# A change to a kernel

A Trainium2 kernel in raw Bass. Each change is traced through the code before it is run; then its result is given, and at the end why.

## The inputs

From the reference program:

~~~python
kernel_name = 'mk_decoder_postln_d2_seqx_r4_4818c7'
~~~

The reference program's inputs, by name, type and shape:

~~~text
x: float32 [32, 128, 256]
ctx_1024: float32 [32, 128, 256]
L0_attn_Wg: float32 [256, 256]
L0_attn_bg: float32 [256]
L0_attn_Wv: float32 [256, 256]
L0_attn_bv: float32 [256]
L0_attn_Wo: float32 [256, 256]
L0_attn_bo: float32 [256]
L0_xattn_Wq: float32 [256, 256]
L0_xattn_bq: float32 [256]
L0_xattn_Wk: float32 [256, 256]
L0_xattn_bk: float32 [256]
L0_xattn_Wv: float32 [256, 256]
L0_xattn_bv: float32 [256]
L0_xattn_Wo: float32 [256, 256]
L0_xattn_bo: float32 [256]
L0_ffn_w_int8: int32 [256, 256]
L0_ffn_weight_scale: float32 []
L0_ffn_bias: float32 [256]
L1_attn_ln_w: float32 [256]
L1_attn_ln_b: float32 [256]
L1_attn_v_w: float32 [512, 256]
L1_attn_v_b: float32 [512]
L1_attn_mx_w: float32 [1152, 256]
L1_attn_mx_b: float32 [1152]
L1_attn_h_w: float32 [256, 512]
L1_attn_h_b: float32 [256]
L1_attn_qk_gamma: float32 [2, 128]
L1_attn_qk_beta: float32 [2, 128]
L1_attn_ema_delta: float32 [256, 16, 1]
L1_attn_ema_alpha: float32 [256, 16, 1]
L1_attn_ema_beta: float32 [256, 16, 1]
L1_attn_ema_gamma: float32 [256, 16]
L1_attn_ema_omega: float32 [256]
L1_attn_rb_alpha: float32 [1, 128]
L1_attn_rb_beta: float32 [1, 128]
L1_xattn_Wq: float32 [1024, 256]
L1_xattn_bq: float32 [1024]
L1_xattn_Wk: float32 [1024, 256]
L1_xattn_bk: float32 [1024]
L1_xattn_Wv: float32 [1024, 256]
L1_xattn_bv: float32 [1024]
L1_xattn_Wo: float32 [256, 1024]
L1_xattn_bo: float32 [256]
L1_ffn_router_w: float32 [8, 256]
L1_ffn_w1: float32 [8, 256, 1024]
L1_ffn_w2: float32 [8, 1024, 256]
~~~

## The kernel

This version passes the check below. Parts that the changes do not touch are left out, as marked.

~~~python
import math
from contextlib import ExitStack
import numpy as np
import concourse.bass as bass
from concourse import mybir
F32 = mybir.dt.float32
BF16 = mybir.dt.bfloat16
I32 = mybir.dt.int32
U32 = mybir.dt.uint32
ALU = mybir.AluOpType
ACT = mybir.ActivationFunctionType
AX = mybir.AxisListType
P = 128
B, S, D = 32, 128, 256
TILES = B * S // P
H = 16
HALF = H // 2
HD = D // H
# ... lines 19 to 38 left out
def item_done(eng, sem, n, inc=1):
    eng.wait_ge(sem, (n + 1) * inc)
def slot_free(eng, sem, n, depth, inc=1):
    if type(n) is int and n < depth:
        return
    eng.wait_ge(sem, (n + (1 - depth)) * inc)
# ... lines 45 to 77 left out
class LoadedAhead:
    G, W = 4, 64
    def __init__(self, kit, inputs):
        self.inputs = inputs
        C = H * self.W // P
# ... lines 83 to 90 left out
        self.l1_w_q, self.l1_w_o = part(0, 2, H * self.W), part(8 * D, C, D)
# ... lines 92 to 115 left out
def l0_attn(nc, x_in, xt_in, wgv, bgv, bvc, wo, bo, ema, gamma, omega, toep, ah, x_out, xs, xo, zero, zeroed):
    with ExitStack() as stack:
        kit = Kit(nc, stack, "l0a")
        gv = kit.sb("gv", [P, TILES, D])
        rn = kit.sb("rn", [P, TILES, H])
        lno = kit.sb("lno", [P, TILES, H])
        ln = kit.sb("ln", [P, TILES, H])
        ident, identb = ah.ident, ah.identb
        lpad, rpad = kit.sb("lpad", [P, 2, H, 32]), kit.sb("rpad", [P, 2, H, 32])
# ... lines 125 to 127 left out
        n2 = kit.sb("n2", [P, TILES, H])
# ... lines 129 to 132 left out
class NormRoots:
# ... lines 134 to 143 left out
    def sum_squares(self, dve, p):
        item_done(dve, self.squared, p)
        dve.tensor_reduce(self.n2[:, 2 * p:2 * p + 2, :].rearrange("p t h -> p (t h)"),
                          self.sq[:, p % 2, :, :].rearrange("p t (h d) -> p (t h) d", h=H), AX.X, ALU.add).then_inc(self.summed, 1)
# ... lines 148 to 168 left out
def l0_attn_project(nc, xt_in, xt, wgv, bgv, ema, gamma, omega, gv, norms, ident, identb, lpad, rpad, kp):
    NP = TILES // 2
    FIRSTS = [0, 1, 2, 4, 8, 12, 16, 20, 24, 28]
    with ExitStack() as stack:
# ... lines 173 to 197 left out
        with nc.Block() as block:
# ... lines 199 to 229 left out
            def _(act):
# ... lines 231 to 238 left out
                def exponentials():
                    act.wait_ge(arg_done, 1)
                    act.activation(ex[:, :, :, :], arg[:, :, :, :], ACT.Exp).then_inc(exp_done, 1)
                sigmoids()
                logarithms()
                exponentials()
# ... lines 245 to 305 left out
def l0_attn_heads(nc, x_in, xt, wgv, bgv, bvc, gv, norms, ident, lpad, rpad, kp, wo, bo, toep, ah, x_out, xs, xo, zero, zeroed):
    G = 4
    VR, XR = 4, 5
    LAST = norms.NC - 1
    rn, lno, ln = norms.rn, norms.lno, norms.ln
    with ExitStack() as stack:
# ... lines 312 to 316 left out
        w_o = kit.sb("w_o", [P, 2, D])
# ... lines 318 to 328 left out
        ot = kit.sb("ot", [P, 2, 2, P])
        x, xb = kit.sb("x", [P, XR, D]), kit.sb("xb", [P, 2, D])
# ... lines 331 to 337 left out
        ps_e = [kit.ps(f"ps_e{i}", [P, 4, P]) for i in range(2)]
        ps_a = [kit.ps(f"ps_a{u}", [P, 4, P]) for u in range(2)]
        names = ("w_loaded", "va_zeroed", "set", "blank", "parted", "v_ready", "v_copied", "l_padded", "r_padded", "transposed", "ops_copied",
                 "scored", "tanh_done", "corr_done", "causal", "bv_spread", "bv_multiplied", "bo_done", "rows_summed", "denom_done", "inv_done", "inv_summed",
                 "suminv_done", "fit_done", "weighted0", "weighted1", "exped", "masked", "e_transposed", "et_copied",
                 "applied", "inverted", "divided", "multiplied", "x_biased", "residual_done", "stats_done", "mv_done", "ln_step", "ln_done", "normed")
        (w_loaded, va_zeroed, set_, blank, parted, v_ready, v_copied, l_padded, r_padded, transposed, ops_copied,
         scored, tanh_done, corr_done, causal, bv_spread, bv_multiplied, bo_done, rows_summed, denom_done, inv_done, inv_summed,
         suminv_done, fit_done, weighted0, weighted1, exped, masked, e_transposed, et_copied,
         applied, inverted, divided, multiplied, x_biased, residual_done, stats_done, mv_done, ln_step, ln_done, normed) = (kit.sem(n) for n in names)
# ... lines 348 to 350 left out
        def walk(steps):
            for s in range(-2, TILES + 8):
                for lag, g in steps:
                    if 0 <= s - lag < TILES:
                        g(s - lag)
# ... lines 356 to 359 left out
        with nc.Block() as block:
            @block.gpsimd
            def _(pool):
# ... lines 363 to 391 left out
                def bias_x(n):
# ... lines 393 to 395 left out
                    slot_free(pool, residual_done, n, 2)
                    pool.tensor_tensor(xb[:, n % 2, :], x[:, n % XR, :], b_o[:, :], ALU.add).then_inc(x_biased, 1)
# ... lines 398 to 407 left out
                walk([(1, weigh_odd), (-2, pads), (0, lambda n: mask_c(n, 1)), (1, lambda n: mask_e(n, 0)), (1, lambda n: mask_e(n, 1)),
                      (2, bias_x), (3, last_of_group(roots)), (-1, lambda n: mask_c(n, 0))])
            @block.sync
            def _(sp):
                sp.dma_start(w_v[:, :, :], wgv.rearrange("(k p) n -> p k n", p=P)[:, :, D:2 * D]).then_inc(w_loaded, 16)
                sp.dma_start(b_v[:, :], bvc).then_inc(w_loaded, 16)
                sp.dma_start(w_o[:, :, :], wo.rearrange("(k p) n -> p k n", p=P)).then_inc(w_loaded, 16)
# ... lines 415 to 433 left out
                def load_ahead(n):
                    if n == 20:
                        ah.load_l0(sp)
                    elif n == 24:
# ... lines 438 to 448 left out
            def _(dve):
                dve.memset(va[:, :, :, 1, :], 0.0).then_inc(va_zeroed, 1)
                norms.sum_squares(dve, TILES // 2 - 1)
                norms.invert(dve, LAST)
                norms.halve(dve, LAST, norms.NC)
                def fold_bias():
                    dve.wait_ge(bv_multiplied, 1)
# ... lines 456 to 461 stand in the diff
                    if u:
                        slot_free(dve, weighted1, n, 2)
                    dve.scalar_tensor_tensor(out=c[:, n % 2, u, :, :].rearrange("p (r g) k -> p r g k", g=2),
                                             in0=f[:, u, :, :].rearrange("p (r g) k -> p r g k", g=2),
                                             scalar=1.0, in1=ps_s[:, :, :, 0, :], op0=ALU.add, op1=ALU.mult).then_inc(corr_done, 1)
                def weigh_even(n):
                    item_done(dve, fit_done, n)
                    slot_free(dve, exped, n, 1, 2)
                    dve.tensor_tensor(wt[:, 0, :, :], c[:, n % 2, 0, :, :], spread(small(3)[:, 0:HALF], P), ALU.mult).then_inc(weighted0, 1)
                def row_sums(n):
                    item_done(dve, causal, 2 * n + 1)
                    dve.tensor_reduce(st[:, n % 2, 0, :, :], c[:, n % 2, :, :, :], AX.X, ALU.add).then_inc(rows_summed, 1)
# ... lines 474 to 479 stand in the diff
                    dve.reciprocal(flat(st[:, n % 2, 1, :, :]), small(1)).then_inc(inv_done, 1)
                def fitness(n):
                    item_done(dve, inv_summed, n)
                    dve.reciprocal(small(2), small(0)).then_inc(suminv_done, 1)
                    item_done(dve, suminv_done, n)
# ... lines 485 to 489 left out
                def divide(n):
                    item_done(dve, applied, n)
                    slot_free(dve, divided, n, 2)
                    dve.reciprocal(rd[:, n % 2, :, :], ps_e[0][:, 2:4, :]).then_inc(inverted, 1)
                    item_done(dve, inverted, n)
                    slot_free(dve, multiplied, n, 2)
                    dve.tensor_tensor(ot[:, n % 2, :, :], ps_e[0][:, 0:2, :], rd[:, n % 2, :, :], ALU.mult).then_inc(divided, 1)
                def residual(n):
                    g, t = n // G, n % G
# ... lines 499 to 513 stand in the diff
                def multiply_bias():
                    pe.wait_ge(w_loaded, 64)
                    pe.wait_ge(bv_spread, 1)
                    for k in range(2):
                        last = pe.matmul(ps_e[1][:, 0:2, :].rearrange("p a b -> p (a b)"), bvs[:, k, :], w_o[:, k, :], start=k == 0, stop=k == 1)
                    last.then_inc(bv_multiplied, 1)
                def project_v(n):
                    if n == 0:
                        multiply_bias()
                    item_done(pe, ops_copied, n, 2)
                    slot_free(pe, v_copied, n, 1)
                    for k in range(2):
                        last = pe.matmul(ps_a[1][:, 2:4, :].rearrange("p a b -> p (a b)"), xt[:, n, k, :], w_v[:, k, :],
                                         start=k == 0, stop=k == 1)
                    last.then_inc(v_ready, 1)
                def transposes(n):
                    item_done(pe, l_padded, n)
                    item_done(pe, r_padded, n)
                    for u in range(2):
                        slot_free(pe, ops_copied, 2 * n + u, 2)
                        if u == 0:
                            slot_free(pe, weighted0, n, 2)
                        else:
                            slot_free(pe, v_copied, n, 1)
                        for g in range(2):
                            at = slice(HALF * u + 4 * g, HALF * u + 4 * g + 4)
                            pe.transpose(ps_a[u][:, g, :], lpad[:, n % 2, at, :].rearrange("p r d -> p (r d)"), ident[:, :])
                            last = pe.transpose(ps_a[u][:, 2 + g, :], rpad[:, n % 2, at, :].rearrange("p r d -> p (r d)"), ident[:, :])
                        last.then_inc(transposed, 1)
                def score(n, u):
                    i = 2 * n + u
                    item_done(pe, ops_copied, i)
                    slot_free(pe, corr_done, i, 1)
                    for g in range(2):
                        for q in range(4):
                            pe.matmul(ps_s[:, q, g, 0, :], ops[32 * q:32 * q + HD, n % 2, u, g, :],
                                      ops[32 * q:32 * q + HD, n % 2, u, g, :], start=True, stop=True)
                    for g in range(2):
                        for q in range(4):
                            last = pe.matmul(ps_s[:, q, g, 1, :], ops[32 * q:32 * q + 32, n % 2, u, g, :],
                                             ops[32 * q:32 * q + 32, n % 2, u, 2 + g, :], start=True, stop=True)
# ... lines 555 to 560 stand in the diff
                def transpose_e(n, j):
                    i = 4 * n + j
                    item_done(pe, masked, 2 * n + j // 2)
                    if j == 0:
# ... lines 565 to 572 stand in the diff
                        last = pe.transpose(ps_e[j % 2][:, h, :], e[:, n % 2, j // 2, 4 * (j % 2) + h, :], ident[:, :])
                    last.then_inc(e_transposed, 1)
                def apply(n):
                    if n == 0:
                        pe.wait_ge(parted, 2)
                        pe.wait_ge(va_zeroed, 1)
                    item_done(pe, v_copied, n)
                    item_done(pe, et_copied, n, 4)
                    for u in range(2):
                        for odd in range(2):
                            for j in range(4):
                                g, q = j // 2, 2 * (j % 2) + odd
                                pe.matmul(ps_e[0][32 * j:32 * j + 32, u, :],
                                                 va[:, n % VR, 4 * u + j, odd:odd + 2, :].rearrange("p a d -> p (a d)"),
                                                 et[:, u, 2 * q + g, :], start=odd == 0, stop=odd == 1)
                        for odd in range(2):
                            for j in range(4):
                                g, q = j // 2, 2 * (j % 2) + odd
                                last = pe.matmul(ps_e[0][32 * j:32 * j + 32, 2 + u, :], on3[:, odd:odd + 2, :].rearrange("p a d -> p (a d)"),
                                                 et[:, u, 2 * q + g, :], start=odd == 0, stop=odd == 1)
                    last.then_inc(applied, 1)
                def multiply(n):
# ... lines 595 to 606 stand in the diff
                norms.roots(act, LAST, norms.NC)
                act.wait_ge(w_loaded, 64)
                act.activation(bvs[:, :, :], b_v[:, :].unsqueeze(2).to_broadcast([P, 2, P]), ACT.Copy).then_inc(bv_spread, 1)
                def copy_v(n):
                    if n == 0:
# ... lines 612 to 614 left out
                    act.activation(va[:, n % VR, :, 0:3:2, :], ps_a[1][:, 2:4, :].rearrange("p a b -> p (a b)").rearrange("p (j a d) -> p j a d", a=2, d=HD),
                                   ACT.Copy).then_inc(v_copied, 1)
                def copy_ops(n):
                    for u in range(2):
# ... lines 619 to 621 left out
                        act.activation(ops[:, n % 2, u, :, :], ps_a[u][:, :, :], ACT.Copy).then_inc(ops_copied, 1)
                def guard(n, u):
                    i = 2 * n + u
                    item_done(act, scored, i)
                    slot_free(act, corr_done, i, 2)
                    act.activation(f[:, u, :, :].rearrange("p (r g) k -> p r g k", g=2), ps_s[:, :, :, 1, :], ACT.Tanh, scale=0.5).then_inc(tanh_done, 1)
                def exponentials(n, u):
                    i = 2 * n + u
# ... lines 630 to 638 stand in the diff
                    g, t = n // G, n % G
                    item_done(act, ln_done, g)
# ... lines 641 to 647 stand in the diff
    NG, GP, PAIRS = TILES // G, G * P, H // 2
    with ExitStack() as stack:
        kit = Kit(nc, stack, "l0x")
        ident, identb = ah.ident, ah.identb
        band = kit.sb("band", [P, 4, P])
        bandb = kit.sb("bandb", [P, 4, P], BF16)
        w_q, w_k, w_v, w_o = ah.l0_w
# ... lines 655 to 659 left out
        xb = kit.sb("xb", [P, 2, G, D])
# ... lines 661 to 669 left out
        ot = kit.sb("ot", [P, 2, 2, P])
# ... lines 671 to 677 left out
        ps_e = [kit.ps(f"ps_e{i}", [P, 4, P]) for i in range(2)]
        ps_p = [kit.ps(f"ps_p{i}", [P, GP]) for i in range(2)]
        kv.share_banks(ps_p)
        names = ("band_set", "band_cut", "band_ready", "biases_loaded", "va_zeroed", "set",
                 "bkp_done", "xt_ready", "xt_copied", "q_projected", "k_projected", "v_projected", "q_biased", "k_biased", "v_biased",
                 "scored", "maxed", "shifted", "exped", "summed", "inverted", "e_scaled", "e_transposed", "et_copied", "applied",
                 "ot_copied", "multiplied", "x_biased", "residual_done", "stats_done", "mv_done", "ln_step", "ln_done", "normed")
        (band_set, band_cut, band_ready, biases_loaded, va_zeroed, set_,
         bkp_done, xt_ready, xt_copied, q_projected, k_projected, v_projected, q_biased, k_biased, v_biased,
         scored, maxed, shifted, exped, summed, inverted, e_scaled, e_transposed, et_copied, applied,
         ot_copied, multiplied, x_biased, residual_done, stats_done, mv_done, ln_step, ln_done, normed) = (kit.sem(n) for n in names)
# ... lines 689 to 707 left out
        def walk(steps):
            for s in range(-G, TILES + 8):
                for lag, count, f in steps:
                    if 0 <= s - lag < count:
                        f(s - lag)
        def at_part(i, f):
            return (i - G, TILES, lambda n: f(n // G) if n % G == 0 else None)
        with nc.Block() as block:
            @block.gpsimd
            def _(pool):
# ... lines 718 to 729 left out
                def bias_x(g):
                    x_ready(pool, g)
                    slot_free(pool, residual_done, g, 2, G)
                    pool.tensor_tensor(xb[:, g % 2, :, :], x_group(g), b_o[:, :].unsqueeze(1).to_broadcast([P, G, D]),
# ... lines 734 to 750 left out
                walk([(1, TILES, scale_e), at_part(5, bias_x), (G + 3, TILES, lambda n: roots(n // G) if n % G == 0 else None)])
# ... lines 752 to 779 left out
            def _(pe):
# ... lines 781 to 802 left out
                def project_v(g):
# ... lines 804 to 810 left out
                def score(n):
                    g, t = n // G, n % G
                    if n == 0:
                        pe.wait_ge(band_ready, 1)
                    item_done(pe, k_biased, g, 4)
                    for u in range(2):
                        slot_free(pe, shifted, 2 * n + u, 2)
                        for c in range(2):
                            for q in range(2):
                                at = slice(32 * (2 * u + q), 32 * (2 * u + q) + 32)
                                pe.matmul(ps_s[u][:, q, 2 * c:2 * c + 2, :], qt[at, g % 2, c, t * P:(t + 1) * P],
                                          kt[at, g % 2, c, :, t * P:(t + 1) * P], start=c == 0, stop=False)
                        for q in range(2):
                            for lo in range(2):
                                rows64, keys64 = slice(64 * lo, 64 * lo + 64), slice(64 - 64 * lo, 128 - 64 * lo)
                                last = pe.matmul(ps_s[u][rows64, q, :, keys64], identb[rows64, rows64], bandb[rows64, :, keys64],
                                                 start=False, stop=True)
                        last.then_inc(scored, 1)
                def transpose_e(n):
                    for j in range(4):
                        item_done(pe, e_scaled, 2 * n + j // 2)
                        if j == 0:
                            slot_free(pe, ot_copied, n, 1)
                        elif j == 1:
                            slot_free(pe, residual_done, n, 2)
                        else:
                            pe.wait_ge(et_copied, 4 * n + j - 1)
                        for i in range(4):
                            last = pe.transpose(ps_e[j % 2][:, i, :], e[:, n % 2, j // 2, 4 * (j % 2) + i, :], ident[:, :])
                        last.then_inc(e_transposed, 1)
                def apply(n):
                    item_done(pe, et_copied, n, 4)
                    item_done(pe, v_biased, n // G, G)
                    for c in range(2):
                        for odd in range(2):
                            for j in range(4):
                                last = pe.matmul(ps_e[0][32 * j:32 * j + 32, c, :],
# ... lines 848 to 850 left out
                def multiply(n):
                    item_done(pe, ot_copied, n)
                    if n + 1 < TILES:
                        pe.wait_ge(et_copied, 4 * (n + 1) + 4)
                    else:
                        slot_free(pe, residual_done, n, 1)
                    for c in range(2):
                        last = pe.matmul(ps_e[1][:, 0:2, :].rearrange("p a b -> p (a b)"), ot[:, n % 2, c, :], w_o[:, c, :],
                                         start=c == 0, stop=c == 1)
                    last.then_inc(multiplied, 1)
# ... lines 861 to 864 left out
                walk([(0, TILES, score), (2, TILES, transpose_e), at_part(0, transposes), at_part(1, project_q), at_part(2, project_k),
                      at_part(3, project_v), (2, TILES, apply), (3, TILES, multiply), (TILES + 1, L0X_LAST, early)])
            @block.scalar
            def _(act):
# ... lines 869 to 888 left out
                def exponentials(n):
                    slot_free(act, e_transposed, n, 2, 4)
                    for u in range(2):
                        item_done(act, shifted, 2 * n + u)
                        act.activation(e[:, n % 2, u, :, :], sx[:, u, :, :], ACT.Exp, scale=HD ** -0.5).then_inc(exped, 1)
                def copy_et(n):
                    slot_free(act, applied, n, 1)
                    for j in range(4):
                        item_done(act, e_transposed, 4 * n + j)
                        act.activation(et[:, j, :, :], ps_e[j % 2][:, :, :], ACT.Copy).then_inc(et_copied, 1)
                def copy_ot(n):
                    item_done(act, applied, n)
                    slot_free(act, multiplied, n, 2)
                    act.activation(ot[:, n % 2, :, :], ps_e[0][:, 0:2, :], ACT.Copy).then_inc(ot_copied, 1)
                def normalise(n):
# ... lines 904 to 908 left out
                walk([(2, TILES, copy_et), at_part(0, copy_xt), at_part(1, bias_q), at_part(2, bias_k), (0, TILES, exponentials),
                      (2, TILES, copy_ot), (8, TILES, normalise), (TILES + 1, 2, lambda n: kv.keep(act, n, n + 1)),
                      (TILES + 5, L0X_LAST - 2, lambda n: kv.keep(act, n + 2, n + 3))])
            @block.vector
            def _(dve):
# ... lines 914 to 944 left out
                def residual(n):
                    g, t = n // G, n % G
                    item_done(dve, multiplied, n)
                    item_done(dve, x_biased, g)
                    slot_free(dve, normed, n, 2 * G)
                    dve.tensor_tensor(r[:, g % 2, t, :], ps_e[1][:, 0:2, :].rearrange("p a b -> p (a b)"), xb[:, g % 2, t, :],
                                      ALU.add).then_inc(residual_done, 1)
                    item_done(dve, residual_done, n)
# ... lines 953 to 957 left out
                walk([(0, TILES, shift), (1, TILES, sums), at_part(3, bias_v), (3, TILES, residual)])
        kit.clear_semaphores()
class ConvolutionInput:
    G, CH = 4, D // 4
# ... lines 962 to 978 left out
    G = 4
# ... lines 980 to 1012 left out
class EarlyKeysValues:
    G, W = 2, 64
    NG, GP, C = TILES // G, G * P, H * W // P
    STEPS = 8
    COUNT = STEPS * NG
    def __init__(self, nc, stack, ctx, w, k_out, v_out):
        kit = Kit(nc, stack, "kv")
        self.ctx, self.w, self.k_out, self.v_out = ctx, w, k_out, v_out
        self.w_kv = kit.sb("w_kv", [P, 2, 2, H * self.W])
# ... lines 1022 to 1026 left out
        self.va = kit.sb("va", [P, 2, self.G, H * self.W])
# ... lines 1028 to 1110 left out
def l0_ffn(nc, x_in, w_int, w_scale, bias_row, ln_w, ln_b, ah, kv, cv, x_out, xn_out):
    magic = 1.5 * 2.0 ** 23
    G = 4
    NG = TILES // G
    with ExitStack() as stack:
# ... lines 1116 to 1125 left out
        xb = kit.sb("xb", [P, 2, G, D])
# ... lines 1127 to 1142 left out
        names = ("w_loaded", "w_ready", "wsd_ready", "set", "x_biased", "squares_summed", "maxed",
                 "ms_done", "rms_done", "top_done", "top_inv", "rate_done", "scale_done", "yscale_done", "scaled", "quantised",
                 "transposed", "xqt_copied", "multiplied", "residual_done", "stats_done", "mv_done", "ln_step", "ln_done",
                 "normed", "renormed", "weighted", "shifted")
        (w_loaded, w_ready, wsd_ready, set_, x_biased, squares_summed, maxed,
         ms_done, rms_done, top_done, top_inv, rate_done, scale_done, yscale_done, scaled, quantised,
         transposed, xqt_copied, multiplied, residual_done, stats_done, mv_done, ln_step, ln_done,
# ... lines 1150 to 1157 left out
        with nc.Block() as block:
# ... lines 1159 to 1193 left out
            def _(pool):
# ... lines 1195 to 1203 left out
                def bias_x(g):
                    item_done(pool, x_loaded[g % 4], g // 4, 16)
                    slot_free(pool, residual_done, g, 2, G)
                    pool.tensor_tensor(xb[:, g % 2, :, :], x[:, g % 4, :, :], over_group(bias[:, :]), ALU.add).then_inc(x_biased, 1)
# ... lines 1208 to 1247 left out
            def _(act):
# ... lines 1249 to 1254 left out
                def copy_xqt(g):
                    item_done(act, transposed, g)
                    slot_free(act, multiplied, g, 1, 2)
                    act.activation(xqt[:, :, :, :], ps_t[g % 2][:, :, :, :], ACT.Copy).then_inc(xqt_copied, 1)
                def apply(g):
# ... lines 1260 to 1271 left out
                for s in range(1, NG + 2):
# ... lines 1273 to 1278 left out
                    if 0 <= s - 2 < NG:
                        apply(s - 2)
# ... lines 1281 to 1284 left out
            def _(pe):
# ... lines 1286 to 1292 left out
                def multiply(g):
                    item_done(pe, xqt_copied, g)
                    slot_free(pe, residual_done, g, 2, G)
                    for t in range(G):
                        for c in range(2):
                            last = pe.matmul(ps_y[g % 2][t // 2][:, t % 2, :], xqt[:, c, t, :], w[:, c, :], start=c == 0, stop=c == 1)
                        if t % 2:
                            last.then_inc(multiplied, 1)
                kv.make(pe, L0X_LAST, L0X_LAST + FFN_FIRST)
                pe.wait_ge(w_ready, 1)
                for s in range(NG):
# ... lines 1304 to 1306 left out
                    multiply(s)
# ... lines 1308 to 1310 left out
            def _(dve):
# ... lines 1312 to 1338 left out
                def residual(g):
# ... lines 1340 to 1343 left out
                    for t in range(G):
                        item_done(dve, multiplied, 2 * g + t // 2)
                        dve.scalar_tensor_tensor(out=r[:, g % 2, t, :], in0=ps_y[g % 2][t // 2][:, t % 2, :],
                                                 scalar=st[:, g % 2, 6, t:t + 1], in1=xb[:, g % 2, t, :],
                                                 op0=ALU.mult, op1=ALU.add).then_inc(residual_done, 1)
                    for t in range(G):
                        item_done(dve, residual_done, G * g + t)
# ... lines 1351 to 1366 left out
                for s in range(NG + 2):
                    if s < NG:
                        quantise(s)
                    if 0 <= s - 1 < NG:
                        residual(s - 1)
# ... lines 1372 to 1377 left out
    G, CH = cv.G, cv.CH
# ... lines 1379 to 1420 left out
def mega_attn(nc, x_in, xn_in, mx_in, ah, kv, cv, mw, x_out):
    G = 4
    NG, GP = TILES // G, G * P
    XT = 3
    with ExitStack() as stack:
# ... lines 1426 to 1466 left out
        names = ("bv_spread", "bv_multiplied", "bv_copied", "half_set", "zq_done", "bhx_done", "rot_done", "rotated", "spread_done", "bias_mm", "bm_done",
                 "xt_ready", "xt_copied", "z_projected", "z_done", "qk_done", "v_projected", "v_biased", "v_done",
                 "scored", "s_biased", "maxed", "shifted", "exped", "summed", "inverted", "e_scaled", "e_transposed", "et_copied",
                 "r_projected", "r_done", "u_projected", "u_biased", "u_done", "attended", "gated", "h_projected", "h_biased",
                 "h_done", "x_doubled", "diff_done", "mixed", "residual_done", "stats_done", "mv_done", "ve_done", "rstd_done",
                 "normed")
        (bv_spread, bv_multiplied, bv_copied, half_set, zq_done, bhx_done, rot_done, rotated, spread_done, bias_mm, bm_done,
         xt_ready, xt_copied, z_projected, z_done, qk_done, v_projected, v_biased, v_done,
         scored, s_biased, maxed, shifted, exped, summed, inverted, e_scaled, e_transposed, et_copied,
         r_projected, r_done, u_projected, u_biased, u_done, attended, gated, h_projected, h_biased,
         h_done, x_doubled, diff_done, mixed, residual_done, stats_done, mv_done, ve_done, rstd_done,
# ... lines 1478 to 1480 left out
        def walk(steps):
            for n in range(-1, NG + 3):
                for lag, f in steps:
                    if 0 <= n - lag < NG:
                        f(n - lag)
        def tiles(a):
            return a.rearrange("l (t b) d -> t l b d", b=BQ)
        with nc.Block() as block:
# ... lines 1489 to 1516 left out
            def _(pool):
# ... lines 1518 to 1520 left out
                def double_x(g):
                    item_done(pool, x_loaded[g % 3], g // 3, 16 * G)
                    slot_free(pool, residual_done, g, 2, 2)
# ... lines 1524 to 1541 left out
            def _(act):
# ... lines 1543 to 1567 left out
                def copy_et(g):
                    item_done(act, e_transposed, g)
                    slot_free(act, attended, g, 1, G)
                    act.activation(et[:, :, :], ps_s[:, :, :], ACT.Copy).then_inc(et_copied, 1)
# ... lines 1572 to 1575 left out
                walk([(-1, lambda g: copy_xt(g, 0)), (0, lambda g: silu_v(g, 0)), (0, exponential), (0, lambda g: tanh_u(g, 0)), (0, lambda g: silu_v(g, 1)), (0, lambda g: silu_r(g, 0)), (-1, lambda g: copy_xt(g, 1)), (0, copy_et), (1, lambda g: silu_h(g, 0)), (0, lambda g: silu_r(g, 1)), (1, lambda g: silu_h(g, 1)), (-1, silu_z), (0, lambda g: tanh_u(g, 1))])
# ... lines 1577 to 1579 left out
            def _(dve):
# ... lines 1581 to 1647 left out
                def mix(g, side):
# ... lines 1649 to 1655 left out
                    slot_free(dve, residual_done, 2 * g + side, 2)
                    dve.scalar_tensor_tensor(out=wg[:, at, :], in0=ut[:, g % 2, at, :], scalar=1.0, in1=df[:, at, :],
                                             op0=ALU.add, op1=ALU.mult).then_inc(mixed, 1)
                def sum_mix(g, side):
# ... lines 1660 to 1663 left out
                    dve.scalar_tensor_tensor(out=res[:, g % 2, at, :], in0=wg[:, at, :], scalar=0.5, in1=x2[:, g % 2, at, :],
                                             op0=ALU.mult, op1=ALU.add).then_inc(residual_done, 1)
                def moments(g, side):
                    item_done(dve, residual_done, 2 * g + side)
                    for t in (2 * side, 2 * side + 1):
                        slot_free(dve, mv_done, G * g + t, G)
                        dve.bn_stats(stats[:, t, :], res[:, g % 2, t, :]).then_inc(stats_done, 1)
                    for t in (2 * side, 2 * side + 1):
                        item_done(dve, stats_done, G * g + t)
                        slot_free(dve, rstd_done, g, 2, 2)
                        dve.bn_aggr(mv[:, g % 2, t, :], stats[:, t, :]).then_inc(mv_done, 1)
                def apply(g, side):
# ... lines 1676 to 1680 left out
                walk([(0, lambda g: bias_u(g, 0)), (0, scale_z), (0, lambda g: bias_v(g, 0)), (0, lambda g: bias_u(g, 1)), (0, shift), (0, lambda g: bias_v(g, 1)), (1, lambda g: bias_h(g, 0)), (0, scale_e), (0, lambda g: gate(g, 0)), (2, lambda g: apply(g, 0)), (0, lambda g: gate(g, 1)), (2, lambda g: apply(g, 1)), (1, lambda g: mix(g, 0)), (1, lambda g: sum_mix(g, 0)), (1, lambda g: bias_h(g, 1)), (1, lambda g: moments(g, 0)), (1, lambda g: mix(g, 1)), (1, lambda g: sum_mix(g, 1)), (1, lambda g: moments(g, 1))])
            @block.tensor
            def _(pe):
# ... lines 1684 to 1705 left out
                def project_v(g, side):
                    pe.wait_ge(xt_copied, 4 * g + 4)
                    for t in (2 * side, 2 * side + 1):
                        if t >= 2:
                            pe.wait_ge(v_biased, G * g + t - 1)
                        elif g:
# ... lines 1712 to 1716 left out
                def score(g):
                    if g == 0:
                        pe.wait_ge(bm_done, 1)
                    item_done(pe, qk_done, g)
                    slot_free(pe, et_copied, g, 1)
                    for t in range(G):
                        last = pe.matmul(ps_s[:, t, :], qt[:, t * P:(t + 1) * P], kt[:, t * P:(t + 1) * P], start=True, stop=True)
                    last.then_inc(scored, 1)
# ... lines 1725 to 1743 left out
                def transpose_e(g):
                    item_done(pe, e_scaled, g)
                    for t in range(G):
                        last = pe.transpose(ps_s[:, t, :], en[:, t, :], ident[:, :])
                    last.then_inc(e_transposed, 1)
                def project_h(g, side):
                    item_done(pe, gated, g, G)
                    for t in (2 * side, 2 * side + 1):
                        if t % 2 == 0 and g + 1 < NG:
                            pe.wait_ge(u_biased, 2 * (g + 1) + t // 2 + 1)
                        elif t % 2 == 0:
# ... lines 1755 to 1762 left out
                def attend(g, side):
                    item_done(pe, et_copied, g)
                    item_done(pe, v_done, g, G)
                    for t in (2 * side, 2 * side + 1):
                        if t >= 2:
                            pe.wait_ge(gated, G * g + t - 1)
                        elif g + 1 < NG:
# ... lines 1770 to 1775 left out
                walk([(0, lambda g: project_u(g, 0)), (0, project_z), (0, lambda g: project_v(g, 0)), (-1, lambda g: transposes(g, 0)), (0, lambda g: project_u(g, 1)), (0, score), (0, lambda g: project_v(g, 1)), (1, lambda g: project_h(g, 0)), (-1, lambda g: transposes(g, 1)), (0, lambda g: project_r(g, 0)), (0, transpose_e), (0, lambda g: project_r(g, 1)), (0, lambda g: attend(g, 0)), (0, lambda g: attend(g, 1)), (1, lambda g: project_h(g, 1))])
# ... lines 1777 to 1781 left out
def l1_xattn(nc, x_in, k_in, v_in, ah, router, w12, xs, xs_zeroed, w_first, xg, w_loaded, xg_loaded, expert, place, split, extra, xo, xo_stored):
    G, W = 2, 64
    NG, GP, C = TILES // G, G * P, H * W // P
    with ExitStack() as stack:
        kit = Kit(nc, stack, "l1x")
        ident = ah.ident
        w_q, w_o, b_q, b_all = ah.l1_w_q, ah.l1_w_o, ah.l1_b_q, ah.l1_b
        x = kit.sb("x", [P, 3, G, D])
        xb = kit.sb("xb", [P, 2, G, D])
        xct = kit.sb("xct", [P, 2, GP])
        qt, kt = kit.sb("qt", [P, 2, C, GP]), kit.sb("kt", [P, 2, C, GP])
        va = kit.sb("va", [P, 2, G, H * W])
# ... lines 1794 to 1798 left out
        ot = kit.sb("ot", [P, C, P])
# ... lines 1800 to 1807 left out
        through = kit.sb("through", [P, EXPERTS, EXPERTS])
# ... lines 1809 to 1829 left out
        ps_e = [kit.ps(f"ps_e{i}", [P, 4, P]) for i in range(2)]
        ps_o = kit.ps("ps_o", [P, C, P])
        ps_p = [kit.ps(f"ps_p{i}", [P, 2 * GP]) for i in range(2)]
        names = ("set", "xct_ready", "xct_copied",
                 "q_projected", "q_biased",
                 "scored", "maxed", "shifted", "exped", "summed", "inverted", "e_scaled", "e_transposed", "et_copied", "applied",
                 "ot_copied", "multiplied", "x_biased", "residual_done", "stats_done", "mv_done", "ln_step", "ln_done", "normed",
                 "r_loaded", "preset", "cut", "y_transposed", "xr_copied", "routed", "lg_copied", "picked", "gate_exped",
                 "counted", "placed", "based", "mapped", "doubled", "numbered")
        (set_, xct_ready, xct_copied,
         q_projected, q_biased,
         scored, maxed, shifted, exped, summed, inverted, e_scaled, e_transposed, et_copied, applied,
         ot_copied, multiplied, x_biased, residual_done, stats_done, mv_done, ln_step, ln_done, normed,
# ... lines 1843 to 1851 left out
        def walk(even, odd):
            for s in range(-G, TILES + 8):
                for lag, f in odd if s % G else even:
                    n = s - lag
                    if lag < 0:
                        if n % G == s % G and n // G < NG:
                            f(n // G)
                    elif 0 <= n < TILES:
                        f(n)
        def part(f, *which):
            return [(-G, lambda g, i=i: f(g, i)) for i in which]
        with nc.Block() as block:
            @block.gpsimd
            def _(pool):
# ... lines 1866 to 1889 left out
                def bias_x(g):
                    item_done(pool, x_loaded[g % 3], g // 3, 16)
                    slot_free(pool, residual_done, g, 2, G)
                    pool.tensor_tensor(xb[:, g % 2, :, :], x[:, g % 3, :, :], b_all[:, :].unsqueeze(1).to_broadcast([P, G, D]),
# ... lines 1894 to 1923 left out
                walk([(0, lambda n: bias_x(n // G)), (0, lambda n: scale_e(n, 0)), (0, lambda n: scale_e(n, 1)), (6, dispatch)],
# ... lines 1925 to 1959 left out
            def _(pe):
# ... lines 1961 to 1968 left out
                def project_q(g, i):
                    if i == 0:
                        item_done(pe, xct_copied, g)
                    elif i == 1:
                        if 0 < g < 4:
                            item_done(pe, q_biased, 4 * (g - 1) + 3)
                        elif g:
                            item_done(pe, based, g - 4)
                    elif i == 2:
                        item_done(pe, q_biased, 4 * g)
                    elif g < 3:
# ... lines 1980 to 1987 left out
                def score(n, u):
                    g, t = n // G, n % G
                    item_done(pe, q_biased, g, 4)
                    item_done(pe, k_loaded[g % 2], g // 2, 16)
                    slot_free(pe, shifted, 2 * n + u, 1)
                    for c in range(4):
                        for q in range(2):
                            at = slice(W * q, W * q + W)
                            last = pe.matmul(ps_s[:, q, c, :], qt[at, g % 2, 4 * u + c, t * P:(t + 1) * P],
                                             kt[at, g % 2, 4 * u + c, t * P:(t + 1) * P], start=True, stop=True)
                    last.then_inc(scored, 1)
                def transpose_e(n, j):
                    item_done(pe, e_scaled, 2 * n + j // 2)
                    slot_free(pe, et_copied, 4 * n + j, 2)
                    for i in range(4):
                        last = pe.transpose(ps_e[j % 2][:, i, :], e[:, n % 2, j // 2, 4 * (j % 2) + i, :], ident[:, :])
                    last.then_inc(e_transposed, 1)
                def apply(n, u):
                    item_done(pe, et_copied, 2 * n + u, 2)
                    item_done(pe, v_loaded[n // G % 2], n // G // 2, 16)
                    slot_free(pe, ot_copied, 2 * n + u, 2)
                    if u == 0:
                        slot_free(pe, residual_done, n, 1)
# ... lines 2011 to 2016 left out
                def multiply(n):
                    item_done(pe, ot_copied, n, 2)
                    for c in range(C):
                        last = pe.matmul(ps_o[:, 0:2, :].rearrange("p a b -> p (a b)"), ot[:, c, :], w_o[:, c, :],
                                         start=c == 0, stop=c == C - 1)
                    last.then_inc(multiplied, 1)
                def transpose_y(rg):
# ... lines 2024 to 2026 left out
                    elif rg >= 1:
# ... lines 2028 to 2050 left out
                walk([(0, lambda n: score(n, 0)), (2, multiply), (-G, transposes), (6, lambda n: count(n // G)), (0, lambda n: score(n, 1)), (1, lambda n: transpose_e(n, 2)), (1, lambda n: transpose_e(n, 3))] +
                     part(project_q, 0) +
                     [(1, lambda n: apply(n, 0)), (0, lambda n: transpose_e(n, 0)), (0, lambda n: transpose_e(n, 1))] +
                     part(project_q, 1) + [(1, lambda n: apply(n, 1)), (4, lambda n: transpose_y(n // G))],
                     [(0, lambda n: score(n, 0)), (5, lambda n: route(n // G)), (2, multiply), (1, lambda n: transpose_e(n, 2)), (1, lambda n: transpose_e(n, 3)), (0, lambda n: score(n, 1))] +
                     part(project_q, 2) +
                     [(1, lambda n: apply(n, 0)), (0, lambda n: transpose_e(n, 0)), (0, lambda n: transpose_e(n, 1))] +
                     part(project_q, 3) + [(1, lambda n: apply(n, 1))])
            @block.scalar
            def _(act):
# ... lines 2061 to 2071 left out
                def exponentials(n, u):
                    slot_free(act, e_transposed, 2 * n + u, 4, 2)
                    item_done(act, shifted, 2 * n + u)
                    act.activation(e[:, n % 2, u, :, :], sx[:, u, :, :], ACT.Exp, scale=W ** -0.5).then_inc(exped, 1)
                def copy_et(n, j):
                    slot_free(act, applied, 2 * n + j // 2, 2)
                    item_done(act, e_transposed, 4 * n + j)
                    act.activation(et[:, j, :, :], ps_e[j % 2][:, :, :], ACT.Copy).then_inc(et_copied, 1)
                def copy_ot(n, u):
                    item_done(act, applied, 2 * n + u)
                    slot_free(act, multiplied, n, 1)
                    act.activation(ot[:, 4 * u:4 * u + 4, :], ps_o[:, 4 * u:4 * u + 4, :], ACT.Copy).then_inc(ot_copied, 1)
                def normalise(g):
# ... lines 2085 to 2101 left out
                walk([(2, lambda n: copy_ot(n, 1)), (0, lambda n: exponentials(n, 0)), (-G, copy_xct), (1, lambda n: copy_et(n, 2)), (1, lambda n: copy_et(n, 3)), (4, lambda n: normalise(n // G)), (6, lambda n: gate_exp(n // G)), (0, lambda n: exponentials(n, 1)), (1, lambda n: copy_ot(n, 0))] +
                     part(bias_q, 0) + [(0, lambda n: copy_et(n, 0))] + part(bias_q, 1) +
                     [(0, lambda n: copy_et(n, 1)), (4, lambda n: copy_xr(n // G))],
                     [(2, lambda n: copy_ot(n, 1)), (0, lambda n: exponentials(n, 0)), (1, lambda n: copy_et(n, 2)), (1, lambda n: copy_et(n, 3))] +
                     part(bias_q, 2) +
                     [(1, lambda n: copy_ot(n, 0)), (0, lambda n: copy_et(n, 0)), (0, lambda n: exponentials(n, 1)), (0, lambda n: copy_et(n, 1))] +
                     part(bias_q, 3))
            @block.vector
            def _(dve):
# ... lines 2111 to 2128 left out
                def residual(n):
                    g, t = n // G, n % G
                    item_done(dve, multiplied, n)
                    item_done(dve, x_biased, g)
                    slot_free(dve, doubled, n, 2 * G)
                    dve.tensor_tensor(r[:, g % 2, t, :], ps_o[:, 0:2, :].rearrange("p a b -> p (a b)"), xb[:, g % 2, t, :],
                                      ALU.add).then_inc(residual_done, 1)
                    item_done(dve, residual_done, n)
# ... lines 2137 to 2228 left out
                walk([(0, lambda n: shift(n, 0)), (2, residual), (0, lambda n: sums(n, 0)), (0, lambda n: shift(n, 1)), (6, lambda n: place_rows(n // G)), (0, lambda n: sums(n, 1))],
                     [(0, lambda n: shift(n, 0)), (0, lambda n: sums(n, 0)), (2, residual), (0, lambda n: shift(n, 1)), (5, lambda n: take_logits(n // G)), (5, lambda n: pick_expert(n // G, 0)), (0, lambda n: sums(n, 1)), (5, lambda n: pick_expert(n // G, 1))])
# ... lines 2231 to 2234 left out
def moe_experts(nc, ah, w12, w_first, xg, w_first_loaded, xg_first_loaded, expert, place, split, extra, xs, xo, xo_stored, x_out):
# ... lines 2236 to 2238 left out
    with ExitStack() as stack:
# ... lines 2240 to 2285 left out
        with nc.Block() as block:
# ... lines 2287 to 2377 left out
            def _(act):
# ... lines 2379 to 2390 left out
                def apply(b):
# ... lines 2392 to 2395 left out
                unrolled(NB, [(0, root), (0, apply)])
            @block.vector
            def _(dve):
# ... lines 2399 to 2448 left out
                def moments(t):
                    item_done(dve, r_loaded[t // YB], 0, 16)
                    dve.bn_stats(stats[:, t, :], r[:, t // YB, t % YB, :]).then_inc(stats_done, 1)
                    item_done(dve, stats_done, t)
                    dve.bn_aggr(mv[:, t, :], stats[:, t, :]).then_inc(mv_done, 1)
# ... lines 2454 to 2460 left out
                unrolled(TILES, [(0, moments), (YB + 1, lambda t: invert(t // YB) if t % YB == 0 else None)])
# ... lines 2462 to 2493 left out
def decoder_stages(nc, t, out, kit):
# ... lines 2495 to 2502 left out
    k1, v1 = (nc.dram_tensor(n, (EarlyKeysValues.NG, P, 2 * H * 64), F32, kind="Internal").ap() for n in ("k1", "v1"))
# ... lines 2504 to 2567 left out
~~~

## The check

Each version is built for the chip and then run in the instruction-level simulator with its race detector on. The run must end, and the outputs must be finite and agree with the reference within bounds. A version can fail by a data race, a semaphore race, a deadlock, NaN or inf, wrong values, a read of memory that it has not written, or a refusal by the build. The simulator fills memory that was never written with NaN and refuses most reads of bytes that still belong to an earlier tile. The race detector takes semaphore waits and drains, with what follows from them, as order. Queue order serves between TensorE's matmuls and transposes, except in the row-tile case below; on another engine it does not order a compute instruction's write after an earlier compute instruction's read, whatever the distance. It also counts as data races, when nothing orders them, two engines on one PSUM bank and 32-partition quadrant, reads included; two matmuls from different row tiles of one tiling mode into one bank and quadrant; and two Pool instructions in which different Q7 cores both read or both write the same 16 partitions, the cores being counted from each operand's start partition. A wait on an engine's compute instruction covers its earlier compute instructions. Most reads of SBUF or PSUM bytes last written under another tensor's name are refused, padding included.

## Change 1, to the kernel above

~~~diff
--- before.py
+++ after.py
@@ -456,6 +456,8 @@
                     dve.tensor_tensor(b_o[:, :], ps_e[1][:, 0:2, :].rearrange("p a b -> p (a b)"), b_o[:, :], ALU.add).then_inc(bo_done, 1)
                 def small(i):
                     return ps_a[0][:, i, 0:H]
+                def parts(a):
+                    return a.rearrange("p (a b) -> p a b", a=4)
                 def correlate(n, u):
                     i = 2 * n + u
                     item_done(dve, tanh_done, i)
@@ -474,6 +476,8 @@
                     item_done(dve, rows_summed, n)
                     if n + 1 < TILES:
                         dve.wait_ge(ops_copied, 2 * (n + 1) + 1)
+                    if n >= 2:
+                        item_done(dve, multiplied, n - 2)
                     dve.tensor_scalar(small(1), flat(st[:, n % 2, 0, :, :]), 0.25 / S, 1.0, ALU.mult, ALU.add).then_inc(denom_done, 1)
                     item_done(dve, denom_done, n)
                     slot_free(dve, inv_summed, n, 2)
@@ -499,15 +503,17 @@
                     item_done(dve, multiplied, n)
                     item_done(dve, x_biased, n)
                     slot_free(dve, normed, n, 2 * G)
-                    dve.tensor_tensor(r[:, g % 2, t, :], ps_e[1][:, 0:2, :].rearrange("p a b -> p (a b)"), xb[:, n % 2, :],
+                    dve.tensor_tensor(parts(r[:, g % 2, t, :]), ps_a[0][:, :, H:H + D // 4], parts(xb[:, n % 2, :]),
                                       ALU.add).then_inc(residual_done, 1)
+                def moments(n):
+                    g, t = n // G, n % G
                     item_done(dve, residual_done, n)
                     slot_free(dve, mv_done, n, 2)
                     dve.bn_stats(stats[:, n % 2, :], r[:, g % 2, t, :]).then_inc(stats_done, 1)
                     item_done(dve, stats_done, n)
                     slot_free(dve, ln_done, g, 2)
                     dve.bn_aggr(mv[:, g % 2, t, :], stats[:, n % 2, :]).then_inc(mv_done, 1)
-                walk([(1, weigh_even), (0, lambda n: fold_bias() if n == 0 else None), (0, lambda n: correlate(n, 1)), (2, divide), (0, row_sums), (2, residual), (-1, lambda n: correlate(n, 0)), (0, fitness)])
+                walk([(1, weigh_even), (0, lambda n: fold_bias() if n == 0 else None), (3, moments), (0, lambda n: correlate(n, 1)), (2, divide), (0, row_sums), (2, residual), (-1, lambda n: correlate(n, 0)), (0, fitness)])
             @block.tensor
             def _(pe):
                 pe.wait_ge(set_, 4)
@@ -555,6 +561,8 @@
                     last.then_inc(scored, 1)
                 def sum_inverse(n):
                     item_done(pe, inv_done, n)
+                    if n >= 2:
+                        item_done(pe, residual_done, n - 2)
                     if n + 1 < TILES:
                         pe.wait_ge(ops_copied, 2 * (n + 1) + 1)
                     pe.matmul(ps_a[0][:, 0, 0:H], ones[:, :], flat(st[:, n % 2, 1, :, :]), start=True, stop=True).then_inc(inv_summed, 1)
@@ -565,8 +573,6 @@
                         slot_free(pe, divided, n, 1)
                     elif j == 1 and n == 0:
                         pe.wait_ge(bo_done, 1)
-                    elif j == 1:
-                        slot_free(pe, residual_done, n, 1)
                     else:
                         pe.wait_ge(et_copied, i - 1)
                     for h in range(4):
@@ -595,12 +601,11 @@
                     if n == 0:
                         pe.wait_ge(w_loaded, 64)
                     item_done(pe, divided, n)
-                    item_done(pe, et_copied, n, 4)
                     for k in range(2):
-                        last = pe.matmul(ps_e[1][:, 0:2, :].rearrange("p a b -> p (a b)"), ot[:, n % 2, k, :], w_o[:, k, :],
+                        last = pe.matmul(ps_a[0][:, :, H:H + D // 4], ot[:, n % 2, k, :], w_o[:, k, :].rearrange("p (a b) -> p a b", a=4),
                                          start=k == 0, stop=k == 1)
                     last.then_inc(multiplied, 1)
-                walk([(3, multiply), (2, lambda n: transpose_e(n, 0)), (0, project_v), (2, lambda n: transpose_e(n, 1)), (1, sum_inverse), (2, lambda n: transpose_e(n, 2)), (2, lambda n: transpose_e(n, 3)), (0, lambda n: score(n, 1)), (2, apply), (-1, transposes), (-1, lambda n: score(n, 0))])
+                walk([(3, multiply), (2, lambda n: transpose_e(n, 0)), (2, lambda n: transpose_e(n, 1)), (0, project_v), (2, lambda n: transpose_e(n, 2)), (1, sum_inverse), (2, lambda n: transpose_e(n, 3)), (0, lambda n: score(n, 1)), (2, apply), (-1, transposes), (-1, lambda n: score(n, 0))])
             @block.scalar
             def _(act):
                 norms.logarithms(act, LAST, norms.NC)
@@ -630,9 +635,9 @@
                     item_done(act, weighted1 if u else weighted0, n)
                     slot_free(act, e_transposed, i, 4, 2)
                     act.activation(e[:, n % 2, u, :, :], wt[:, u, :, :], ACT.Exp).then_inc(exped, 1)
-                def copy_et(n):
+                def copy_et(n, which):
                     slot_free(act, applied, n, 1)
-                    for j in range(4):
+                    for j in which:
                         item_done(act, e_transposed, 4 * n + j)
                         act.activation(et[:, j // 2, 4 * (j % 2):4 * (j % 2) + 4, :], ps_e[j % 2][:, :, :], ACT.Copy).then_inc(et_copied, 1)
                 def normalise(n):
@@ -641,7 +646,7 @@
                     slot_free(act, stored[t], g, 1, 16)
                     act.activation(y[:, t, :], r[:, g % 2, t, :], ACT.Identity, scale=lnm[:, g % 2, 0, t:t + 1],
                                    bias=lnm[:, g % 2, 1, t:t + 1]).then_inc(normed, 1)
-                walk([(8, normalise), (2, lambda n: exponentials(n, 1)), (0, lambda n: guard(n, 0)), (2, copy_et), (0, copy_v), (0, lambda n: guard(n, 1)), (1, lambda n: exponentials(n, 0)), (-1, copy_ops)])
+                walk([(8, normalise), (2, lambda n: exponentials(n, 1)), (0, lambda n: guard(n, 0)), (2, lambda n: copy_et(n, (0, 1))), (0, copy_v), (2, lambda n: copy_et(n, (2, 3))), (0, lambda n: guard(n, 1)), (1, lambda n: exponentials(n, 0)), (-1, copy_ops)])
         kit.clear_semaphores()
 def l0_xattn(nc, x_in, ctx4, bv, bo, ah, kv, x_out):
     G = 4
~~~

### Trace

1. Hunks in order.
- `parts(a)`: views 256 columns as [P, 4, 64].
- `row_sums`: adds a DVE wait on `multiplied` for n-2 before the write of `small(1)` in `ps_a[0]`.
- `residual`: reads `ps_a[0][:, :, 16:80]` instead of `ps_e[1]`. The moments become their own step at lag 3.
- `sum_inverse`: adds a PE wait on `residual_done` for n-2.
- `transpose_e`: drops the j == 1 wait on `residual_done`, so n > 0 falls into `pe.wait_ge(et_copied, i - 1)`.
- `multiply`: writes `ps_a[0]`, drops the `et_copied` wait. The PE walk moves `project_v` and `sum_inverse`.
- `copy_et`: takes `which`; ACT calls it for (0, 1), then `copy_v`, then (2, 3).

2. Shapes and operands. `ps_a[0]` is [P, 4, 128] fp32, 2048 bytes, one bank. Columns H to H + D // 4 are 16 to 80, so four runs of 64 give 256 outputs. `w_o[:, k, :]` as [P, 4, 64] matches in order, and `parts` of `r` and `xb` match too. `residual` has one PSUM input, which the Trainium skill's PSUM page allows on VectorE. The `small(i)` columns are 0 to 16 of each group, so the product does not touch those bytes.

3. Accumulation. Does a `start=True` elsewhere in the bank clear the bits between k = 0 and k = 1 of `multiply`? The two matmuls are consecutive on PE, so nothing comes between. The others in this bank, transposes and `sum_inverse`, are single writes with no later addition. The Trainium skill's PSUM page says clearing affects bits, not data, so a product already there stays intact.

4. Does `multiply` overwrite transposed operands that ACT has not copied? Take n = 10: `multiply(8)` is first in PE step 11, after `transposes(11)` and `score(11, 0)` at the end of step 10. `score(11, 0)` has `item_done(pe, ops_copied, i)` with i = 22, so `ops_copied` is at least 23, which is the u = 0 copy of tile 11. PE has passed that wait before `multiply(8)`, so neither data nor the bank collides with ACT.

5. Does `multiply(8)` meet a DVE access to the bank? Earlier DVE accesses are `residual(7)` and `fitness(9)` in step 9, and `weigh_even(9)` at the start of step 10. `transposes(11)` waits `slot_free(pe, weighted0, n, 2)`, count 10, which is `weigh_even(9)`, covering the earlier DVE instructions. The next DVE access is `row_sums(10)` writing `small(1)`. It now waits for `multiplied` at 9, which is `multiply(8)`. Both sides are ordered.

6. After that, `row_sums(10)` uses `small(1)` and then `residual(8)` reads the product. PE's next write to the bank is `sum_inverse(10)` in step 11. It waits `inv_done` at 11 and, newly, `residual_done` at 9, which is `residual(8)`. Then `fitness(10)` waits `inv_summed`, `weigh_even(10)` follows, and `transposes(12)` waits `weighted0` at 11. The cycle closes without an overlap.

7. Ends of the loop. For n = 0 and 1 no product exists, and both guards are `n >= 2`. At the end there is no `transposes(32)` to hold PE. `multiply(29)` waits `divided` at 30; `divide(29)` comes after `weigh_even(30)` in DVE step 31, and `row_sums(31)` waits `multiplied` at 30. `multiply(30)` waits `divide(30)`, which is after `weigh_even(31)` in DVE step 32. `multiply(31)` waits `divide(31)` in step 33, after `residual(30)` in step 32. Each wait covers the earlier DVE reads.

8. `ps_e[1]` without the residual wait. At n = 0, j = 1 still waits `bo_done`, which covers `fold_bias`. For n = 5, j = 1, i = 21 and PE waits `et_copied` at 20, all four copies of tile 4, including j = 3 from `ps_e[1]`. j = 2 waits 21 and j = 3 waits 22. `multiply` no longer uses this bank, so dropping its `et_copied` wait loses nothing. Its operand `ot` is guarded by `divided`, and its reuse by `slot_free(dve, multiplied, n, 2)`.

9. Deadlock: `row_sums(10)` in DVE step 10 needs `multiply(8)` in PE step 11. PE must finish step 10. `score(11, 0)` needs `corr_done` at 22, `correlate(10, 1)`, which DVE issues before `row_sums(10)`. `transposes(11)` needs `weigh_even(9)`, first in DVE step 10. `divide(8)` needs `apply(8)` of PE step 10 and stands before `row_sums(10)`. No cycle there.

10. Deadlock through the new residual wait: `sum_inverse(10)` in PE step 11 needs `residual(8)`, which needs `bias_x(8)` in Pool step 10. That stands after `mask_e(9, 1)`, which rests on the `exponentials(9, 1)` early in ACT step 11. That ACT step is reached once PE step 10 has supplied `transposes(11)` for `copy_ops(11)`; the `normalise(3)` before it needs group 0 only. None of these needs `sum_inverse(10)`: `weighted1` for tile 9 rests on the preceding fitness. The bodies of `mask_e` and `weigh_odd` are left out; the printed order shows no cycle.

11. ACT against PE in step 11: ACT does `copy_et(9, (0, 1))`, `copy_v(11)`, `copy_et(9, (2, 3))`; PE does transposes 0 and 1, `project_v(11)`, transpose 2, `sum_inverse(10)`, transpose 3. `copy_v(11)` waits for `project_v(11)`, which needs no later copy. Transpose 2 needs `et_copied` at 37, delivered before `copy_v`. The orders agree. Both calls keep `slot_free(act, applied, n, 1)`, so `et` is safe.

12. Moments one step later. `moments(n)` waits `residual_done`, `mv_done` two back, and `ln_done`. For group 0, `moments(3)` is third in DVE step 6; the Pool roots step is at lag 3, step 6, and `normalise(0)` is in ACT step 8. Could DVE stall? Before `moments(3)` stands only `weigh_even(5)`, which needs `exponentials(4, 1)` early in ACT step 6. `r` is rewritten by `residual(n)` after `normed` at n - 7, that is after `normalise(n - 8)`, which follows that tile's moments. The last, `moments(31)`, falls in step 34, inside the range ending at 39.

13. Did the moved `residual_done` wait order other DVE pairs? `correlate(n + 1, 0)` rewrites `c` that `weigh_even(n - 1)` read in the same step. The waits on `inverted` in `divide` and on `rows_summed` in `row_sums` come between and cover it; in the last steps no such correlate exists. `small(1)` is rewritten after the wait on `rows_summed`, later than its readers. Lines 485-489 are left out, but `fitness` opens with waits of its own.

14. Weighing: no open fault remains. The riskiest access is `multiply` writing the bank that holds the small statistics. It is closed by `item_done(dve, multiplied, n - 2)` on one side and `item_done(pe, residual_done, n - 2)` on the other, with `weighted0` before. The forecast is a pass; the remaining doubt is a cycle through the left-out Pool lines.

Verdict before the run: it passes the check (chance of passing: 88 in 100).

### Result

The version passed the check. It also gave the right result on a Trainium2 chip.

## Why change 1 passed

A near version failed with a data race:

~~~text
PsumBankConflict: PSUM bank conflict (core 0): DVE READ(l0ah_ps_a1) and the earlier Activation READ(l0ah_ps_a1) both use PSUM bank 7, partitions 0-31, and nothing orders them: the earlier instruction is Activation instruction #40 and engine DVE is only synchronized with Activation instructions through #35.
Prior Instruction I-6420 : ACT Activation wait:S[l0ah_v_ready]>=4 out=[dt.float32@l0ah_va_set+1152:[[1536, 128], [48, 8], [32, 2], [1, 16]]] in=[dt.float32@l0ah_ps_a1_set+256:[[512, 128], [1, 256]], 0, 1, 0] func=ActivationFunctionType.Copy  update:S[l0ah_v_copied]++1
[cut]
~~~

From that version to this one (the hunks that bear on the fault; 5 others are left out):

~~~diff
--- before.py
+++ after.py
@@ -475,4 +477,6 @@
                     if n + 1 < TILES:
                         dve.wait_ge(ops_copied, 2 * (n + 1) + 1)
+                    if n >= 2:
+                        item_done(dve, multiplied, n - 2)
                     dve.tensor_scalar(small(1), flat(st[:, n % 2, 0, :, :]), 0.25 / S, 1.0, ALU.mult, ALU.add).then_inc(denom_done, 1)
                     item_done(dve, denom_done, n)
@@ -500,6 +504,8 @@
                     item_done(dve, x_biased, n)
                     slot_free(dve, normed, n, 2 * G)
-                    dve.tensor_tensor(r[:, g % 2, t, :], ps_a[1][:, 0:2, :].rearrange("p a b -> p (a b)"), xb[:, n % 2, :],
+                    dve.tensor_tensor(parts(r[:, g % 2, t, :]), ps_a[0][:, :, H:H + D // 4], parts(xb[:, n % 2, :]),
                                       ALU.add).then_inc(residual_done, 1)
+                def moments(n):
+                    g, t = n // G, n % G
                     item_done(dve, residual_done, n)
                     slot_free(dve, mv_done, n, 2)
@@ -558,4 +562,6 @@
                 def sum_inverse(n):
                     item_done(pe, inv_done, n)
+                    if n >= 2:
+                        item_done(pe, residual_done, n - 2)
                     if n + 1 < TILES:
                         pe.wait_ge(ops_copied, 2 * (n + 1) + 1)
@@ -596,12 +602,9 @@
                         pe.wait_ge(w_loaded, 64)
                     item_done(pe, divided, n)
-                    if n + 3 < TILES:
-                        item_done(pe, ops_copied, n + 3, 2)
-                    slot_free(pe, residual_done, n, 1)
                     for k in range(2):
-                        last = pe.matmul(ps_a[1][:, 0:2, :].rearrange("p a b -> p (a b)"), ot[:, n % 2, k, :], w_o[:, k, :],
+                        last = pe.matmul(ps_a[0][:, :, H:H + D // 4], ot[:, n % 2, k, :], w_o[:, k, :].rearrange("p (a b) -> p a b", a=4),
                                          start=k == 0, stop=k == 1)
                     last.then_inc(multiplied, 1)
-                walk([(3, multiply), (2, lambda n: transpose_e(n, 0)), (0, project_v), (2, lambda n: transpose_e(n, 1)), (1, sum_inverse), (2, lambda n: transpose_e(n, 2)), (2, lambda n: transpose_e(n, 3)), (0, lambda n: score(n, 1)), (2, apply), (-1, transposes), (-1, lambda n: score(n, 0))])
+                walk([(3, multiply), (2, lambda n: transpose_e(n, 0)), (2, lambda n: transpose_e(n, 1)), (0, project_v), (2, lambda n: transpose_e(n, 2)), (1, sum_inverse), (2, lambda n: transpose_e(n, 3)), (0, lambda n: score(n, 1)), (2, apply), (-1, transposes), (-1, lambda n: score(n, 0))])
             @block.scalar
             def _(act):
~~~

The riskiest place is the product's new home, the bank of `ps_a[0]`, which ACT reads in `copy_ops` and DVE reads and writes for the small statistics. The rule, from the message and the PSUM page, is that two engines on one bank and quadrant need an order even when both read.

For tile 8, `multiply(8)` follows `score(11, 0)`, whose `item_done(pe, ops_copied, i)` waits for 23, the u = 0 copy of tile 11. `residual(8)` waits for `multiplied`, so it follows that copy. The next `copy_ops` from this bank follows `transposes(12)`, which waits for `weighted0` at 11; `weigh_even(10)` comes after `residual(8)` on DVE. `row_sums` waits for `multiplied` and `sum_inverse` for `residual_done`.

The near version put the product in `ps_a[1][:, 0:2, :]`. The named ACT instruction waits for `v_ready` at 4 and starts at element 256 of `ps_a1`: it is `copy_v(3)`. The DVE reader is cut off, but is likely `residual(0)`, the only printed DVE read of `ps_a[1]` there. The wait behind it, that of `multiply(0)` for `ops_copied` at 8, covers tile 3's copies and stops short of `copy_v(3)`, a later ACT instruction. The columns differ, but the bank is shared. In this version no printed DVE line touches `ps_a[1]`.

The trace in hindsight. The forecast was right. Steps 4 to 6 decided it: `ops_copied` at 23 before the product, `multiplied` at 9 before `small(1)`, `residual_done` at 9 before `sum_inverse(10)`, and `weighted0` at 11 before the next transposes. The ACT-against-DVE pair of reads that broke the near version was never posed as its own question; it follows by joining steps 4, 5 and 6. Step 10 rested partly on the left-out bodies of `weigh_odd` and `mask_e`, and step 13 set aside the left-out part of `fitness`. The pass settles the doubt about a deadlock through Pool for the simulated run, and the separate chip run also gave the right result.

To carry over. When a matmul result moves into a PSUM bank that other engines already use, list every engine's accesses to that whole bank, reads included and columns ignored, and find the wait that orders each pair of different engines.
